# A change to a kernel

A Trainium2 kernel in raw Bass. Each change is traced through the code before it is run; then its result is given, and at the end why.

## The inputs

The reference program's inputs, by name, type and shape:

~~~text
x: float32 [16, 128, 256]
ctx_1024: float32 [16, 128, 128]
fside_BxSx2_0: float32 [16, 128, 2]
L0_attn_Wi: float32 [256, 256]
L0_attn_Wf: float32 [256, 256]
L0_attn_Wg: float32 [256, 256]
L0_attn_Wo: float32 [256, 256]
L0_attn_g_norm_weight: float32 [256]
L0_xattn_Wq: float32 [256, 256]
L0_xattn_Wkv: float32 [128, 512]
L0_xattn_Wout: float32 [256, 256]
L0_xattn_bout: float32 [256]
L0_ffn_w_gate: float32 [1024, 256]
L0_ffn_w_up: float32 [1024, 256]
L0_ffn_w_down: float32 [256, 1024]
~~~

## The kernel

This version passes the check below. Parts that the changes do not touch are left out, as marked.

~~~python
from contextlib import ExitStack
import concourse.bass as bass
from concourse import mybir
ALU = mybir.AluOpType
ACT = mybir.ActivationFunctionType
AX = mybir.AxisListType
F32 = mybir.dt.float32
F16 = mybir.dt.float16
P = 128
EPS = 1e-5
QMAX = 127.0
ROUND = 1536.0
def wait(eng, sem, value):
    if isinstance(value, int) and value <= 0:
        return
    eng.wait_ge(sem, value)
class Pipeline:
    def __init__(self, n, stages, unroll, first):
        self.n, self.stages, self.unroll, self.first = n, stages, unroll, first
    def at(self, step, s, only=None, **more):
        step(s % self.unroll, *[s - k if 0 <= s - k < self.n and (only is None or k in only) else None
                                for k in range(self.stages)], **more)
    def loop(self, eng, step):
        with eng.Fori(self.first, self.n // self.unroll) as turn:
            for u in range(self.unroll):
                step(u, *[turn * self.unroll + (u - k) for k in range(self.stages)])
def mixer_layer(nc, ctx, res, x, weights, gnw, B, S, D):
    G = 2
    NG = B // G
    DC = D // P
    GP = G * DC
    X, QS, region_w, region_g, ident, ident16, ones, K, psum, psum16, WqS, boutS, wmean = res
    ROOT = D ** -0.5
    I_, F_, G_, O_ = range(4)
    def sb(name, shape, dt=F32):
        return ctx.enter_context(nc.sbuf_tensor(name, shape, dt))
    def sem(name):
        return ctx.enter_context(nc.semaphore(name))
    n_w = 4 * DC * D
    W = region_w[:, 0:n_w].rearrange("p (n c d) -> p n c d", n=4, c=DC)
    Wlow = region_w[:, n_w:n_w + n_w // 2].bitcast(F16).rearrange("p (n c d) -> p n c d", n=4, c=DC)
    Wter = sb("Wter", [P, 4, DC, D], F16)
    WT = sb("WT", [P, DC, 4, D], F16)
# ... lines 44 to 48 left out
    junk = sb("junk", [P, 3, G, D], F16)
# ... lines 50 to 52 left out
    U = sb("U", [P, G, D], F16); XT = sb("XT", [P, G, DC, P], F16)
# ... lines 54 to 60 left out
    UO = sb("UO", [P, G, D], F16); OT = sb("OT", [P, G, DC, P], F16)
    Y = X; X1 = X
# ... lines 63 to 90 left out
    def span(t):
        return slice(t * G, (t + 1) * G) if isinstance(t, int) else bass.ds(t * G, G)
    def one(t, b):
        return slice(t * G + b, t * G + b + 1) if isinstance(t, int) else bass.ds(t * G + b, 1)
# ... lines 95 to 98 left out
    def loads(sp):
        for n, w in enumerate(weights):
            sp.dma_start(W[:, n], w.rearrange("(c p) d -> p c d", p=P)).then_inc(w_in[n], 16)
        sp.dma_start(gn[:], gnw.rearrange("(c p) -> p c", p=P), allow_slow_non_contiguous=True).then_inc(gn_in, 16)
        for n in range(4):
            sp.dma_start(X[:, 4 * n:4 * n + 4, :],
                         x[4 * n:4 * n + 4].rearrange("b s d -> s b d")).then_inc(x_in[n], 16)
    def gpsimd(pool):
# ... lines 107 to 111 left out
        nc.gpsimd.affine_select(out=ident[:], in_=ones[:], compare_op=ALU.is_equal, fill=0.0, base=0,
# ... lines 113 to 151 left out
    def scalar(act):
# ... lines 153 to 157 left out
        def step(_, f, m, b, c, d, e):
# ... lines 159 to 175 left out
            if e is not None:
                act.wait_ge(q_done, e + 1)
                act.activation(flat(QS[:, span(e), :]), flat(ps_y), ACT.Copy).then_inc(Q_done, 1)
            if m is not None:
                act.activation(flat(GG[:, span(m), :]), flat(ps_g), ACT.Copy)
# ... lines 181 to 194 left out
            if d is not None:
                act.wait_ge(x1T_done, d + 1)
                wait(act, q_done, d)
                act.activation(X1T[:], ps_x1t, ACT.Copy).then_inc(X1T_done, 1)
        return step
    def vector(dve):
        dve.wait_ge(consts, 2)
        dve.tensor_copy(ident16[:], ident[:]).then_inc(consts, 1)
        dve.wait_ge(gn_in, 16)
        for c in range(DC):
            dve.tensor_scalar(gn_diag[:, c], ident[:], gn[:, c:c + 1], None, ALU.mult).then_inc(diag_done, 1)
# ... lines 206 to 221 left out
        def step(_, f, m, b, c, d, e):
            if f is not None:
                wait(dve, xT_done, f)
                for k in range(G):
                    ins = dve.tensor_scalar(U[:, k], tile(X, f, k), xq[:, one(f, k)], ROUND, ALU.mult, ALU.add)
# ... lines 227 to 251 left out
            if b is not None:
                dve.wait_ge(oo_done, b + 1)
                dve.tensor_reduce(oabs[:, span(b)], GG[:, span(b), :], AX.X, ALU.max,
# ... lines 255 to 282 left out
            if c is not None:
                dve.wait_ge(y_done, c + 1)
                for k in range(G):
                    ins = dve.scalar_tensor_tensor(out=tile(Y, c, k), in0=ps_y[:, k], scalar=do[:, one(c, k)],
                                                   in1=tile(X, c, k), op0=ALU.mult, op1=ALU.add,
# ... lines 288 to 290 left out
    def tensor(pe):
# ... lines 292 to 304 left out
        def step(_, f, m, b, c, d, e):
# ... lines 306 to 331 left out
            if m is not None:
                pe.wait_ge(tanh_done, m + 1)
                wait(pe, ft_done, m)
                for j in range(DC):
                    for k in range(G):
                        ins = pe.transpose(ps_tf[:, j * G + k], TF[:, k, j * P:(j + 1) * P], ident[:])
# ... lines 338 to 340 left out
                for j in range(DC):
                    for k in range(G):
                        ins = pe.transpose(ps_ni[:, j * G + k], NI[:, k, j * P:(j + 1) * P], ident[:])
# ... lines 344 to 363 left out
            if d is not None:
# ... lines 365 to 368 left out
                for k in range(G):
                    for j in range(DC):
                        ins = pe.transpose(ps_x1t[:, k, j], X1S[:, k, j * P:(j + 1) * P], ident[:])
# ... lines 372 to 383 left out
    def group(n):
        return slice(4 * n, 4 * n + 4)
    def x_squares(act, n):
        act.wait_ge(x_in[n], 16)
        for b in range(4 * n, 4 * n + 4):
            ins = act.activation(GG[:, b, :], X[:, b, :], ACT.Square, scale=ROOT, accum_out=xsq[:, b:b + 1])
# ... lines 390 to 396 left out
    def x_scales(dve, n):
        g, s = group(n), 5 * n
        dve.wait_ge(x_in[n], 16)
        dve.tensor_reduce(xabs[:, g], X[:, g, :], AX.X, ALU.max, apply_absolute_value=True).then_inc(xscale_done, 1)
# ... lines 401 to 414 left out
    return dict(x_squares=x_squares, x_rms=x_rms, x_scales=x_scales, loads=loads, gpsimd=gpsimd, scalar=scalar, vector=vector, tensor=tensor,
                steps=Pipeline(NG, 6, 1, 5), NG=NG, Q_done=Q_done, x1_done=x1_done, uo_done=uo_done,
# ... lines 417 to 426 left out
def attention_tables(nc, ctx, res, ctx_in, pos, Wq, Wkv, Wout, bout, B, S, D, HD):
    WqS, WkvS, WoutS, boutS, qcos, qsin, kcos, ksin, exp_scale, region_t = res
    PD = pos.shape[2]
    NF = HD // PD // 2
    A = B * PD * NF
    CD = ctx_in.shape[2]
    def sb(name, shape, dt=F32):
        return ctx.enter_context(nc.sbuf_tensor(name, shape, dt))
    def sem(name):
        return ctx.enter_context(nc.semaphore(name))
    ctx_all = region_t[:].rearrange("p (b d) -> p b d", b=B)
    pos_all = sb("pos_all", [P, B * PD])
    big = sb("big", [P, 3]); bigall = sb("bigall", [P, 3])
    sg = sb("sg", [P, 8])
    arg = sb("arg", [P, 2, A]); turns = sb("turns", [P, 2, A]); turns_i = sb("turns_i", [P, 2, A])
    arg1 = sb("arg1", [P, 2, A]); arg2 = sb("arg2", [P, 2, A]); arg3 = sb("arg3", [P, 2, A])
    sc = sb("sc", [P, 2, A])
    attn_in = sem("attn_in"); pos_in = sem("pos_in")
    big_done = sem("big_done"); bigall_done = sem("bigall_done"); step_done = sem("step_done")
    arg_done = sem("arg_done"); sin_done = sem("sin_done")
    tables_done = sem("tables_done")
    def load_positions(sp):
        sp.dma_start(pos_all[:].rearrange("p (b a) -> p b a", a=PD), pos.rearrange("b s a -> s b a")).then_inc(pos_in, 16)
    def loads(sp):
        sp.dma_start(WqS[:], Wq.rearrange("(c p) d -> p c d", p=P)).then_inc(attn_in, 16)
        sp.dma_start(boutS[:], bout.rearrange("(a d) -> a d", a=1).broadcast_to([P, D])).then_inc(attn_in, 16)
        sp.dma_start(WkvS[:], Wkv).then_inc(attn_in, 16)
        sp.dma_start(ctx_all[:], ctx_in.rearrange("b s d -> s b d")).then_inc(attn_in, 16)
        sp.dma_start(WoutS[:], Wout.rearrange("(c p) d -> p c d", p=P)).then_inc(attn_in, 16)
    def gpsimd(pool):
        pool.wait_ge(big_done, 3)
        nc.gpsimd.partition_all_reduce(bigall[:], big[:], P, bass.bass_isa.ReduceOp.max).then_inc(bigall_done, 1)
    def angles(dve):
        dve.wait_ge(pos_in, 16)
# ... lines 461 to 474 left out
        dve.scalar_tensor_tensor(out=arg2[:], in0=turns_i[:], scalar=TWO_PI_HI - TWO_PI, in1=arg1[:], op0=ALU.mult,
                                 op1=ALU.add).then_inc(step_done, 1)
        dve.wait_ge(step_done, NF + 5)
        dve.tensor_scalar(arg3[:], arg2[:], PI_BELOW, -PI_BELOW, ALU.min, ALU.max).then_inc(arg_done, 1)
    def factors(dve):
        dve.wait_ge(attn_in, 5 * 16)
        dve.tensor_reduce(big[:, 0:1], WqS[:], AX.XY, ALU.max, apply_absolute_value=True).then_inc(big_done, 1)
        dve.tensor_reduce(big[:, 1:2], WkvS[:, 0:D], AX.X, ALU.max, apply_absolute_value=True).then_inc(big_done, 1)
        dve.tensor_reduce(big[:, 2:3], ctx_all[:], AX.XY, ALU.max, apply_absolute_value=True).then_inc(big_done, 1)
        dve.wait_ge(bigall_done, 1)
        dve.tensor_scalar(sg[:, 0:1], bigall[:, 0:1], D / QK_TOP, 1e-30, ALU.mult, ALU.max)
# ... lines 486 to 490 left out
        dve.scalar_tensor_tensor(out=exp_scale[:], in0=sg[:, 0:1], scalar=float(HD) ** -0.5, in1=sg[:, 2:3],
# ... lines 492 to 498 left out
        for f, cos, sin in ((3, qcos, qsin), (4, kcos, ksin)):
            dve.tensor_scalar(cos[:], sc[:, 1], sg[:, f:f + 1], None, ALU.mult)
            pairs = sin[:].rearrange("p (a e) -> p a e", e=2)
            dve.tensor_scalar(pairs[:, :, 0], sc[:, 0], sg[:, f + 2:f + 3], None, ALU.mult)
            ins = dve.tensor_scalar(pairs[:, :, 1], sc[:, 0], sg[:, f:f + 1], None, ALU.mult)
        ins.then_inc(tables_done, 1)
    def scalar(act):
        act.wait_ge(arg_done, 1)
        act.activation(sc[:], arg3[:], ACT.Sin).then_inc(sin_done, 1)
    return dict(load_positions=load_positions, loads=loads, gpsimd=gpsimd, angles=angles, factors=factors,
                scalar=scalar, tables_done=tables_done, attn_in=attn_in)
def attention_layer(nc, ctx, res, ctx_in, B, S, D, H, HD):
    X1, QS, region_k, region_g, region_t, ident, ident16, K, psum, psum16, WkvS, WoutS, qcos, qsin, kcos, ksin, exp_scale = res
    DC = D // P
    R = P // 4
    NT = H // 4
    NCH = 4
    HC = H // NCH
    NA = HD // 2
    NB = 4
    def sb(name, shape, dt=F32):
        return ctx.enter_context(nc.sbuf_tensor(name, shape, dt))
    def sem(name):
        return ctx.enter_context(nc.semaphore(name))
    CS = [sb(f"CS{i}", [P, P]) for i in range(2)]
    CT = sb("CT", [P, P])
    KS = sb("KS", [P, D])
    V = [region_g[:, i * H * R:(i + 1) * H * R].rearrange("p (h r) -> p h r", r=R) for i in range(NB)]
# ... lines 527 to 549 stand in the diff
    AT_done = sem("AT_done"); aT_done = sem("aT_done"); ATT_done = sem("ATT_done"); y_done = sem("y2_done")
    Y_done = sem("Y2_done"); mean_done = sem("mean2_done"); var_done = sem("var2_done"); t1_done = sem("t12_done")
    rstd_done = sem("rstd2_done")
    ps_L = psum[:, 0:2, :].rearrange("p b (h k) -> p b h k", k=P)
    ps_P = psum[:, 2:4, :].rearrange("p b (h k) -> p b h k", k=P)
    ps_T = psum16[:, 4, :].rearrange("p (t k) -> p t k", k=P)
    ps_m = psum16[0:H, 4, 0:P]
    ps_kv = psum[:, 5, :]
    ps_c = psum[:, 5, 0:P]
    ps_v = psum[:, 6, :].rearrange("p (n q) -> p n q", q=P)
    ps_po = psum[:, 7, :]
    ps_heads = psum[:, 7, :].rearrange("p (h r) -> p h r", r=R // 2)
    ps_at = psum[:, 7, 0:D].rearrange("p (c q) -> p c q", q=P)
# ... lines 563 to 568 stand in the diff
                i = ph % 2
                wait(sp, cT_done, t0 - 1)
                sp.dma_start(CS[i][:], ctx_in[t0]).then_inc(c_in[i], 16)
            if t3 is not None:
                i = (ph - 3) % NB
                sp.wait_ge(MT_done, t3 + 1)
                for j in range(4):
                    sp.dma_start(QT[i][R * j + 3 * HD:R * j + 3 * HD + 1, :, :],
                                 MT[NT * j:NT * j + NT, :]).then_inc(shift_in, 16)
        return step
    def gpsimd(pool):
# ... lines 580 to 582 left out
        nc.gpsimd.memset(KA[:], 0.0).then_inc(filled, 1)
        pool.wait_ge(filled, 1)
        nc.gpsimd.memset(KA[:, :, 3 * HD:3 * HD + 1], SHIFT_ROW).then_inc(filled, 1)
# ... lines 586 to 594 left out
        def step(ph, t0, t1_, t2, t3, t4, t5):
            if t0 is not None:
                wait(pool, q2_done, t0)
                rotate(QS[:, t0, :], qcos, qsin, t0, rqA, rqB, RQ, rq_prod, rq_done)
# ... lines 599 to 607 left out
            if t0 is not None:
                pool.wait_ge(k1_done, t0 + 1)
                wait(pool, kT_done, t0)
                nc.gpsimd.tensor_tensor(KA[:, :, HD:2 * HD], RK[:].rearrange("p (h d) -> p h d", d=HD),
                                        KA[:, :, 0:HD], ALU.subtract).then_inc(k2_done, 1)
# ... lines 613 to 617 left out
            if t0 is not None:
                pool.wait_ge(q1_done, t0 + 1)
                wait(pool, qT_done, t0)
                nc.gpsimd.tensor_tensor(QA[:, :, 2 * HD:3 * HD], RQ[:].rearrange("p (h d) -> p h d", d=HD),
                                        QA[:, :, 0:HD], ALU.subtract).then_inc(q2_done, 1)
        return step
    def scalar(act):
        def step(ph, t0, t1_, t2, t3, t4, t5, after_exp=None):
            def exp(t, c):
                if t is None:
                    return
                act.wait_ge(LT_done, NCH * t + c + 1)
                wait(act, pv_done, NCH * t + c - 1)
                act.activation(PB[c % 2][:], ps_P, ACT.Exp, scale=exp_scale[:, 0:1]).then_inc(exp_done, 1)
            if t0 is not None:
                act.wait_ge(cT_done, t0 + 1)
                wait(act, kv_done, t0)
                act.activation(CT[:], ps_c, ACT.Copy).then_inc(CT_done, 1)
            exp(t4, 2)
# ... lines 637 to 645 stand in the diff
                wait(act, rk_prod, t0)
                act.activation(KS[:], ps_kv[:, 0:D], ACT.Copy).then_inc(K_done, 1)
            if t4 is not None:
                act.wait_ge(pv_done, NCH * t4 + NCH)
                wait(act, poT_done, t4)
                act.activation(PO[:], ps_v, ACT.Copy).then_inc(PO_done, 1)
            if after_exp is not None:
# ... lines 653 to 662 stand in the diff
                wait(act, var_done, t5)
                act.activation(junk[:], Y[:, t5, :], ACT.Square, bias=nmean_r[:, col(t5)], scale=D ** -0.5,
                               accum_out=yvar[:, col(t5)]).then_inc(var_done, 1)
            if t4 is not None:
                act.wait_ge(aT_done, t4 + 1)
                wait(act, y_done, t4)
                act.activation(ATT[:], ps_at, ACT.Copy).then_inc(ATT_done, 1)
            exp(t3, 1)
        return step
    def vector(dve):
        dve.wait_ge(filled, 2)
        def step(ph, t0, t1_, t2, t3, t4, t5):
            def rowmax(c):
                if t2 is None:
                    return
# ... lines 678 to 693 stand in the diff
                wait(dve, AT_done, t4)
                dve.reciprocal(rs[:], ps_heads[:, :, HD]).then_inc(rs_done, 1)
            if t4 is not None:
                dve.wait_ge(rs_done, t4 + 1)
                wait(dve, aT_done, t4)
                dve.tensor_tensor(AT[:], ps_heads[:, :, 0:HD], rs[:].unsqueeze(2).broadcast_to([P, H, HD]),
                                  ALU.mult).then_inc(AT_done, 1)
            if t1_ is not None:
                dve.wait_ge(qT_done, t1_ + 1)
                dve.tensor_copy(QT[(ph - 1) % NB][:], ps_T).then_inc(QT_done, 1)
            rowmax(3)
            if t0 is not None:
                dve.wait_ge(rk_done, t0 + 1)
                wait(dve, kT_done, t0)
                ka = KA[:].rearrange("p h (r d) -> p h r d", d=HD)
                dve.tensor_copy(ka[:, :, 0:3:2], RK[:].rearrange("p (h d) -> p h d", d=HD).unsqueeze(2)
                                .broadcast_to([P, H, 2, HD])).then_inc(k1_done, 1)
            if t2 is not None:
                dve.wait_ge(max_done, NCH * t2 + NCH)
                wait(dve, mT_done, t2)
                dve.tensor_scalar(MN[:], M[:], -1.0 / SHIFT_ROW, None, ALU.mult).then_inc(mn_done, 1)
            if t5 is not None:
                dve.wait_ge(rstd_done, t5 + 1)
                dve.tensor_scalar(X2[:, t5, :], Y[:, t5, :], nmean[:, col(t5)], rstd[:, col(t5)], ALU.add,
                                  ALU.mult).then_inc(X2_done, 1)
# ... lines 719 to 722 left out
            if t0 is not None:
                dve.wait_ge(rq_done, t0 + 1)
                wait(dve, qT_done, t0)
                dve.tensor_copy(QA[:, :, 0:2 * HD].rearrange("p h (r d) -> p h r d", r=2),
                                RQ[:].rearrange("p (h d) -> p h d", d=HD).unsqueeze(2).broadcast_to([P, H, 2, HD])).then_inc(q1_done, 1)
            if t2 is not None:
                dve.wait_ge(mT_done, t2 + 1)
                wait(dve, shift_in, 64 * t2)
                dve.tensor_copy(MT[:], ps_m).then_inc(MT_done, 1)
        return step
    def tensor(pe):
        def step(ph, t0, t1_, t2, t3, t4, t5, after_exp=None):
            def logits(c):
                if t2 is None:
                    return
# ... lines 738 to 749 stand in the diff
                    return
                i = (ph - lag) % NB
# ... lines 752 to 761 stand in the diff
                    return
                if c == 0:
                    pe.wait_ge(V_done, t + 1)
                    wait(pe, PO_done, t)
                pe.wait_ge(exp_done, NCH * t + c + 1)
                for e in range(2):
                    for g in range(4):
                        h = HC * c + 2 * g + e
                        ins = pe.matmul(ps_v[R * g:R * g + R, c], V[(ph - lag) % NB][:, h],
                                        PB[c % 2][:, g // 2, 2 * (g % 2) + e],
                                        start=(e == 0), stop=(e == 1), tile_position=(0, R * g))
                ins.then_inc(pv_done, 1)
            logits(0)
            if t0 is not None:
                pe.wait_ge(c_in[ph % 2], 16 * (t0 // 2 + 1) if isinstance(t0, int) else (t0 + 2 - ph % 2) * 8)
                wait(pe, V_done, t0)
                pe.transpose(ps_c, CS[ph % 2][:], ident[:]).then_inc(cT_done, 1)
            logitsT(t4, 4, 2)
            values(t4, 4, 1)
            if t1_ is not None:
                pe.wait_ge(k2_done, t1_ + 1)
                wait(pe, MT_done, t1_ - 1)
                ka = KA[:].rearrange("p h r -> p (h r)")
                for n in range(NT):
                    ins = pe.transpose(ps_T[:, n], ka[:, n * P:(n + 1) * P], ident16[:])
                ins.then_inc(kT_done, 1)
# ... lines 788 to 790 left out
            if t0 is not None:
                pe.wait_ge(CT_done, t0 + 1)
                pe.matmul(ps_kv, CT[:], WkvS[:], start=True, stop=True).then_inc(kv_done, 1)
            logits(2)
            values(t4, 4, 3)
            if after_exp is not None:
                after_exp()
# ... lines 798 to 805 stand in the diff
                ins.then_inc(qT_done, 1)
            if t4 is not None:
                pe.wait_ge(PO_done, t4 + 1)
                wait(pe, Y_done, t4)
                for n in range(NCH):
                    ins = pe.transpose(ps_po[:, n * P:(n + 1) * P], PO[:, n], ident[:])
                ins.then_inc(poT_done, 1)
# ... lines 813 to 821 stand in the diff
            if t4 is not None:
                pe.wait_ge(ATT_done, t4 + 1)
                for n in range(DC):
                    ins = pe.matmul(ps_y, ATT[:, n], WoutS[:, n], start=(n == 0), stop=(n == DC - 1))
                ins.then_inc(y_done, 1)
            if t2 is not None:
                pe.wait_ge(mn_done, t2 + 1)
# ... lines 829 to 831 left out
        return step
    def fill_values(pool, i):
# ... lines 834 to 845 stand in the diff
    DC, IC = D // P, I // P
    n_w = 3
    size = IC * D
    NT = 2 * n_w
    def sb(name, shape, dt=F32):
        return ctx.enter_context(nc.sbuf_tensor(name, shape, dt))
    def sem(name):
        return ctx.enter_context(nc.semaphore(name))
    raw = region_k[:, 0:n_w * size].rearrange("p (n k) -> p n k", n=n_w)
    low = region_k[:, n_w * size:n_w * size + size // 2].bitcast(F16)
    ter = region_w[:, 0:n_w * size // 2].bitcast(F16).rearrange("p (n k) -> p n k", n=n_w)
    wabs = sb("fwabs", [P, n_w]); thr = sb("fthr", [P, n_w]); nthr = sb("fnthr", [P, n_w])
    w_in = [sem(f"fw_in{n}") for n in range(n_w)]
    abs_done = sem("abs_done"); tot_done = sem("tot_done"); mean_done = sem("fmean_done"); thr_done = sem("fthr_done")
    low_done = sem("low_done"); ter_done = sem("ter_done"); T_done = sem("T_done"); WT_done = sem("fWT_done")
    WT2_done = sem("fWT2_done")
    ps_t = [psum16[:, 2 + b % 2, :] for b in range(NT)]
    ps_tot = psum[:, 7, 0:n_w]
    def loads(sp):
        for n, w in enumerate((w_gate, w_up, w_down)):
            sp.dma_start(raw[:, n].rearrange("p (c d) -> p c d", c=w.shape[0] // P),
# ... lines 867 to 871 left out
    def total(pe):
        pe.wait_ge(abs_done, n_w)
        pe.matmul(ps_tot, ones[:], wabs[:], start=True, stop=True).then_inc(tot_done, 1)
        pe.wait_ge(mean_done, 1)
    def thresholds(dve):
        dve.wait_ge(tot_done, 1)
        dve.tensor_scalar(wmean[:, 4:4 + n_w], ps_tot, 1.0 / (D * I), EPS, ALU.mult, ALU.add).then_inc(mean_done, 1)
        dve.wait_ge(mean_done, 1)
        dve.tensor_scalar(thr[:], wmean[:, 4:4 + n_w], 0.5, None, ALU.mult)
        dve.tensor_scalar(nthr[:], wmean[:, 4:4 + n_w], -0.5, None, ALU.mult).then_inc(thr_done, 1)
        dve.wait_ge(thr_done, 1)
    def ternary(dve, n):
        wait(dve, ter_done, n)
        dve.tensor_scalar(low, raw[:, n], nthr[:, n:n + 1], None, ALU.is_lt).then_inc(low_done, 1)
        dve.wait_ge(low_done, n + 1)
        dve.scalar_tensor_tensor(out=ter[:, n], in0=raw[:, n], scalar=thr[:, n:n + 1], in1=low,
                                 op0=ALU.is_gt, op1=ALU.subtract).then_inc(ter_done, 1)
    def transposes(pe, n):
        pe.wait_ge(ter_done, n_w)
# ... lines 891 to 904 left out
    def second_bank(act, n):
        act.wait_ge(T_done, 2 * n + 2)
        act.activation(FW[:, 2 * n + 1], ps_t[1], ACT.Copy).then_inc(WT2_done, 1)
    return dict(loads=loads, magnitudes=magnitudes, total=total, thresholds=thresholds, ternary=ternary,
                transposes=transposes, first_bank=first_bank, second_bank=second_bank, n_w=n_w,
                ter_done=ter_done, WT_done=WT_done, WT2_done=WT2_done)
def ffn_layer(nc, ctx, res, out, B, S, D, I):
    X2, region_q, region_g, FW, ident16, K, wmean, psum, psum16 = res
    DC, IC = D // P, I // P
# ... lines 914 to 917 left out
    def sb(name, shape, dt=F32):
        return ctx.enter_context(nc.sbuf_tensor(name, shape, dt))
    def sem(name):
        return ctx.enter_context(nc.semaphore(name))
# ... lines 922 to 924 left out
    U = sb("FU", [P, D], F16); XT = sb("FXT", [P, DC, P], F16)
    SG = region_q[:, 0:I]
    HH = region_q[:, I:3 * I].rearrange("p (b i) -> p b i", b=2)
    UH = region_q[:, 3 * I:3 * I + I // 2].bitcast(F16)
    HT = region_g[:, I:2 * I].bitcast(F16).rearrange("p (b c q) -> p b c q", b=2, q=P)
# ... lines 930 to 934 left out
    junk = region_g[:, 0:D // 2].bitcast(F16)
# ... lines 936 to 948 left out
    def col(t):
        return slice(t, t + 1) if isinstance(t, int) else bass.ds(t, 1)
    def half(n):
        return slice(n * HI, n * HI + HI)
    def sync(sp):
        with sp.Fori(0, B) as t:
            sp.wait_ge(out_done, t + 1)
            sp.dma_start(out[t], OUT[:, t, :]).then_inc(stored, 16)
        sp.wait_ge(stored, 16 * B)
    def gpsimd(pool):
        def step(ph, t0_, t1_, t2, t3, t4, t5, t6):
            if t2 is not None:
                n = 4 * t2
                pool.wait_ge(habs_done, t2 + 1)
                nc.gpsimd.tensor_tensor(t0[:, 0:1], habs[:, col(t2)], us[:, col(t2)], ALU.mult).then_inc(chain, 1)
# ... lines 964 to 969 left out
                nc.gpsimd.tensor_tensor(hs[:, col(t2)], t0[:, 2:3], wmean[:, DOWN:DOWN + 1], ALU.mult)
                pool.wait_ge(chain, n + 4)
                nc.gpsimd.tensor_tensor(hq[:, col(t2)], t0[:, 3:4], us[:, col(t2)], ALU.mult).then_inc(hscale_done, 1)
# ... lines 973 to 983 left out
    def scalar(act):
        def step(ph, t0_, t1_, t2, t3, t4, t5, t6):
            if t1_ is not None:
                for n in range(2):
                    act.wait_ge(gate_done[n], t1_ + 1)
                    wait(act, hh_done[n], t1_)
                    act.activation(SG[:, half(n)], ps_gate[n], ACT.Silu,
# ... lines 991 to 996 left out
            if t3 is not None:
                act.wait_ge(hT_done, t3 + 1)
                wait(act, y_done, t3 - 1)
                act.activation(HT[:, (ph + 1) % 2], ps_hT, ACT.Copy, bias=-ROUND).then_inc(HT_done, 1)
            if t2 is not None:
                act.wait_ge(hscale_done, t2 + 1)
                wait(act, hT_done, t2)
                act.activation(UH[:], HH[:, ph], ACT.Copy, bias=ROUND, scale=hq[:, col(t2)]).then_inc(uh_done, 1)
        return step
    def vector(dve):
        def step(ph, t0_, t1_, t2, t3, t4, t5, t6):
# ... lines 1008 to 1014 left out
            if t1_ is not None:
                hh = HH[:, (ph + 1) % 2]
                for n in range(2):
# ... lines 1018 to 1020 left out
                    dve.tensor_tensor(hh[:, half(n)], SG[:, half(n)], ps_up[n], ALU.mult).then_inc(hh_done[n], 1)
# ... lines 1022 to 1026 left out
            if t1_ is not None:
                for n in range(2):
                    dve.wait_ge(hh_done[n], t1_ + 1)
                dve.tensor_reduce(habs[:, col(t1_)], hh, AX.X, ALU.max,
# ... lines 1031 to 1036 left out
    def tensor(pe):
        def step(ph, t0_, t1_, t2, t3, t4, t5, t6):
            if t1_ is not None:
                pe.wait_ge(XT_done, t1_ + 1)
                for n in range(2):
                    for psx, w, free, done in ((ps_gate, gateT, sg_done, gate_done), (ps_up, upT, hh_done, up_done)):
                        wait(pe, free[n], t1_)
                        for c in range(DC):
                            ins = pe.matmul(psx[n], XT[:, c], w[c][:, half(n)], start=(c == 0), stop=(c == DC - 1))
# ... lines 1046 to 1058 left out
            if t4 is not None:
                pe.wait_ge(HT_done, t4 + 1)
                wait(pe, Y_done, t4)
                for c in range(IC):
                    ins = pe.matmul(ps_y, HT[:, ph, c], downT[:, c], start=(c == 0), stop=(c == IC - 1))
                ins.then_inc(y_done, 1)
        return step
    def scales(dve, group, lo, hi):
        t = slice(lo, hi)
        dve.tensor_reduce(xabs[:, t], X2[:, t, :], AX.X, ALU.max, apply_absolute_value=True).then_inc(scales_done, 1)
# ... lines 1069 to 1076 left out
    return dict(sync=sync, gpsimd=gpsimd, scalar=scalar, vector=vector, tensor=tensor, scales=scales,
                steps=Pipeline(B, 7, 2, 3))
# ... lines 1079 to 1086 left out
def decoder_layer(nc, x, ctx_in, pos, Wi, Wf, Wg, Wo, gnw, Wq, Wkv, Wout, bout, w_gate, w_up, w_down, out):
    B, S, D = x.shape
    H = 32
    HD = D // H
    I = w_gate.shape[0]
    assert S == P and ctx_in.shape[2] == P
    with ExitStack() as ctx:
        def sb(name, shape, dt=F32):
            return ctx.enter_context(nc.sbuf_tensor(name, shape, dt))
        DC = D // P
        X = sb("X", [P, B, D])
        region_q = sb("region_q", [P, B * D])
        region_k = sb("region_k", [P, 3 * 2 * I + I])
# ... lines 1100 to 1102 left out
        QS = region_q[:].rearrange("p (b d) -> p b d", b=B)
        ident = sb("ident", [P, P]); ident16 = sb("ident16", [P, P], F16); ones = sb("ones", [P, P])
        K = Constants(sb, B)
        wmean = sb("wmean", [P, 8])
        WqS = sb("WqS", [P, DC, D]); WkvS = sb("WkvS", [P, 2 * D]); WoutS = sb("WoutS", [P, DC, D])
        boutS = sb("boutS", [P, D])
        qcos = sb("qcos", [P, B * HD // 2]); qsin = sb("qsin", [P, B * HD]); kcos = sb("kcos", [P, B * HD // 2])
        ksin = sb("ksin", [P, B * HD]); exp_scale = sb("exp_scale", [P, 1])
        FW = sb("FW", [P, 6, I], F16)
        psum = ctx.enter_context(nc.psum_tensor("psum", [P, 8, 512], F32))
        psum16 = psum[:].bitcast(F16)
        tables = attention_tables(nc, ctx, (WqS, WkvS, WoutS, boutS, qcos, qsin, kcos, ksin, exp_scale, region_t),
                                  ctx_in, pos, Wq, Wkv, Wout, bout, B, S, D, HD)
        mixer = mixer_layer(nc, ctx, (X, QS, region_w, region_g, ident, ident16, ones, K, psum, psum16, WqS, boutS,
                                      wmean), x, (Wi, Wf, Wg, Wo), gnw, B, S, D)
        attn = attention_layer(nc, ctx, (X, QS, region_k, region_g, region_t, ident, ident16, K, psum, psum16, WkvS,
                                         WoutS, qcos, qsin, kcos, ksin, exp_scale), ctx_in, B, S, D, H, HD)
        ffw = ffn_weights(nc, ctx, (FW, region_k, region_w, ident16, ones, wmean, psum, psum16), w_gate, w_up, w_down,
                          D, I)
        ffn = ffn_layer(nc, ctx, (X, region_q, region_g, FW, ident16, K, wmean, psum, psum16), out, B, S, D, I)
# ... lines 1123 to 1130 left out
        NG, NCH = mixer["NG"], attn["NCH"]
        with nc.Block() as block:
            @block.sync
            def _(sp):
                tables["load_positions"](sp)
                mixer["loads"](sp)
                tables["loads"](sp)
                ffw["loads"](sp)
                step = attn["sync"](sp)
                for s in range(A_LOOP):
                    attn["steps"].at(step, s)
                attn["steps"].loop(sp, step)
                for s in range(A_END, A_ALL):
                    attn["steps"].at(step, s)
                ffn["sync"](sp)
            @block.gpsimd
# ... lines 1147 to 1153 stand in the diff
                    if s == 0:
                        mixer["x_rms"](pool, 1)
                    if s == 1:
                        mixer["x_rms"](pool, 2)
                    if s == 2:
                        mixer["x_rms"](pool, 3)
                    if s == 1:
                        tables["gpsimd"](pool)
                    if s == 2:
                        pool.wait_ge(tables["attn_in"], 5 * 16)
                mixer["steps"].loop(pool, mix)
                for k in range(2):
                    pool.wait_ge(mixer["uo_done"], 2 * k + 2)
                    attn["fill_values"](pool, k)
                mixer["steps"].at(mix, M_END)
                for k in range(BESIDE):
                    mixer["steps"].at(mix, M_END + 1 + k)
                    if k < 2:
                        pool.wait_ge(mixer["uo_done"], 2 * (k + 2) + 2 if k == 0 else NG)
                        attn["fill_values"](pool, k + 2)
                    if k == 0:
# ... lines 1175 to 1182 stand in the diff
                attn["steps"].loop(pool, att)
                feed = ffn["gpsimd"](pool)
                for s in range(A_END, A_ALL):
# ... lines 1186 to 1194 left out
            def _(act):
                act.preload_act_table_set("silu_and_others")
                mix = mixer["scalar"](act)
                tables["scalar"](act)
                mixer["x_squares"](act, 0)
                for s in range(mixer["steps"].first):
# ... lines 1201 to 1207 left out
                    if s < 2:
                        ffw["magnitudes"](act, s)
                    if s == 1:
                        ffw["magnitudes"](act, 2)
                mixer["steps"].loop(act, mix)
                mixer["steps"].at(mix, M_END)
                act.preload_act_table_set("exp_and_others")
                att = attn["scalar"](act)
# ... lines 1216 to 1227 stand in the diff
                feed = ffn["scalar"](act)
                def silu_table():
                    act.preload_act_table_set("silu_and_others")
                for s in range(A_END, A_ALL):
                    attn["steps"].at(att, s, after_exp=silu_table if s == LAST_EXP else None)
                    if s == LAST_EXP:
                        act.wait_ge(attn["rq_done"], B)
# ... lines 1235 to 1242 left out
            def _(dve):
                tables["angles"](dve)
                mix = mixer["vector"](dve)
                for s in range(mixer["steps"].first):
# ... lines 1247 to 1253 left out
                    if s == 1:
                        tables["factors"](dve)
                    if s == 2:
                        ffw["thresholds"](dve)
                    if s == 3:
                        ffw["ternary"](dve, 0)
                    if s == 4:
                        ffw["ternary"](dve, 1)
                        ffw["ternary"](dve, 2)
                mixer["steps"].loop(dve, mix)
                mixer["steps"].at(mix, M_END)
                att = attn["vector"](dve)
# ... lines 1266 to 1275 stand in the diff
                feed = ffn["vector"](dve)
                for s in range(A_END, A_ALL):
                    attn["steps"].at(att, s)
                    if s >= A_ALL - BESIDE:
                        dve.wait_ge(attn["rq_done"], B)
                        ffn["steps"].at(feed, s - (A_ALL - BESIDE))
                    if s == A_END + 1:
                        dve.wait_ge(attn["X2_done"], 1 * B // 4)
                        ffn["scales"](dve, 0, 0 * B // 4, 1 * B // 4)
                    if s == A_END + 2:
                        dve.wait_ge(attn["X2_done"], 3 * B // 4)
                        ffn["scales"](dve, 1, 1 * B // 4, 3 * B // 4)
                dve.wait_ge(attn["X2_done"], 4 * B // 4)
# ... lines 1289 to 1295 left out
            def _(pe):
                mix = mixer["tensor"](pe)
                for s in range(mixer["steps"].first):
                    mixer["steps"].at(mix, s)
                    if s == 2:
                        ffw["total"](pe)
                    if s == 3:
                        pe.wait_ge(tables["attn_in"], 5 * 16)
                mixer["steps"].loop(pe, mix)
                mixer["steps"].at(mix, M_END)
                att = attn["tensor"](pe)
                banks = mixer["banks_read"]
                pe.wait_ge(banks["i"], NG)
                pe.wait_ge(banks["g"], NG)
                for k in range(BESIDE):
                    mixer["steps"].at(mix, M_END + 1 + k)
                    ffw["transposes"](pe, k)
# ... lines 1313 to 1321 left out
                pe.wait_ge(ffw["WT_done"], ffw["n_w"])
                pe.wait_ge(ffw["WT2_done"], ffw["n_w"])
                pe.wait_ge(banks["h"], NG)
                pe.wait_ge(banks["x1T"], NG)
                pe.wait_ge(banks["y"], NG)
                pe.wait_ge(banks["q"], NG)
                for s in range(BESIDE, A_LOOP):
                    attn["steps"].at(att, s)
                attn["steps"].loop(pe, att)
                feed = ffn["tensor"](pe)
                GATE_UP = 1
                def gate_up():
                    pe.wait_ge(attn["max_done"], NCH * B)
                    pe.wait_ge(attn["exp_done"], NCH * B)
                    ffn["steps"].at(feed, GATE_UP, only=(GATE_UP,))
                for s in range(A_END, A_ALL):
                    attn["steps"].at(att, s, after_exp=gate_up if s == LAST_EXP else None)
                    if s == A_ALL - BESIDE:
                        pe.wait_ge(attn["MT_done"], B)
                    if s == A_ALL - BESIDE + 2:
                        pe.wait_ge(attn["V_done"], B)
# ... lines 1343 to 1369 left out
~~~

## The check

Each version is built for the chip and then run in the instruction-level simulator with its race detector on. The run must end, and the outputs must be finite and agree with the reference within bounds. A version can fail by a data race, a semaphore race, a deadlock, NaN or inf, wrong values, a read of memory that it has not written, or a refusal by the build. The simulator fills memory that was never written with NaN and refuses most reads of bytes that still belong to an earlier tile.

## Change 1, to the kernel above

~~~diff
--- before.py
+++ after.py
@@ -527,23 +527,22 @@
     rqA = sb("rqA", [P, D]); rqB = sb("rqB", [P, D]); rkA = sb("rkA", [P, D]); rkB = sb("rkB", [P, D])
     RQ = sb("RQ", [P, D]); RK = sb("RK", [P, D])
     QA = sb("QA", [P, H, R], F16); KA = sb("KA", [P, H, R], F16)
-    nq, nk = NT * P // 2, NT * 4 * P // 2
+    nq = NT * P // 2
     QT = [region_t[:, i * nq:(i + 1) * nq].bitcast(F16).rearrange("p (n q) -> p n q", q=P) for i in range(NB)]
-    kt_space = [sb(f"kt{i}", [P, nk])[:] for i in range(NB - 1)] + [region_k[:, 0:nk]]
-    KT = [space.bitcast(F16).rearrange("p (n j q) -> p n j q", j=4, q=P) for space in kt_space]
+    KT = [sb(f"kt{i}", [P, NT, P], F16) for i in range(NB)]
     M = sb("M", [P, 4, NT]); MN = sb("MN", [P, 4, NT], F16); MT = sb("MT", [H, P], F16)
     PB = [sb(f"PB{i}", [P, 2, HC // 2, P]) for i in range(2)]
     PO = sb("PO", [P, NCH, P]); rs = sb("rs", [P, H]); AT = sb("AT", [P, H, HD]); ATT = sb("ATT", [P, DC, P])
     Y = X1; X2 = X1
     ysum = sb("y2sum", [P, B]); nmean = sb("n2mean", [P, B]); yvar = sb("y2var", [P, B])
     rstd = sb("r2std", [P, B]); nmean_r = sb("n2mean_r", [P, B]); t1 = sb("t12", [P, 1]); junk = sb("junk2", [P, D], F16)
-    filled = sem("filled"); V_filled = sem("V_filled"); KT_filled = sem("KT_filled"); X2_done = sem("X2_done")
+    filled = sem("filled"); V_filled = sem("V_filled"); X2_done = sem("X2_done")
     c_in = [sem(f"c_in{i}") for i in range(2)]
     cT_done = sem("cT_done"); CT_done = sem("CT_done"); kv_done = sem("kv_done"); K_done = sem("K_done"); V_done = sem("V_done")
     rq_prod = sem("rq_prod"); rq_done = sem("rq_done"); rk_prod = sem("rk_prod"); rk_done = sem("rk_done")
     q1_done = sem("q1_done"); k1_done = sem("k1_done"); q2_done = sem("q2_done"); k2_done = sem("k2_done")
     kT_done = sem("kT_done"); qT_done = sem("qT_done"); QT_done = sem("QT_done")
-    KT_low_done = sem("KT_low_done"); KT_high_done = sem("KT_high_done")
+    KT_done = sem("KT_done")
     L_done = sem("L_done"); max_done = sem("max_done"); mn_done = sem("mn_done"); mT_done = sem("mT_done")
     MT_done = sem("MT_done"); shift_in = sem("shift_in"); LT_done = sem("LT_done"); exp_done = sem("exp_done")
     pv_done = sem("pv_done"); PO_done = sem("PO_done"); poT_done = sem("poT_done"); rs_done = sem("rs_done")
@@ -563,6 +562,8 @@
     ps_y = psum[:, 7, 0:D]
     def col(t):
         return slice(t, t + 1) if isinstance(t, int) else bass.ds(t, 1)
+    def slots(c):
+        return 4 * (c // 2), 2 * (c % 2)
     def sync(sp):
         def step(ph, t0, t1_, t2, t3, t4, t5):
             if t0 is not None:
@@ -637,9 +638,7 @@
             if t1_ is not None:
                 act.wait_ge(kT_done, t1_ + 1)
                 wait(act, LT_done, NCH * (t1_ - 3))
-                for j in range(2, 4):
-                    ins = act.activation(KT[(ph - 1) % NB][R * j:R * j + R, :, j], ps_T[R * j:R * j + R], ACT.Copy)
-                ins.then_inc(KT_high_done, 1)
+                act.activation(KT[(ph - 1) % NB][:], ps_T, ACT.Copy).then_inc(KT_done, 1)
             exp(t4, 3)
             if t0 is not None:
                 act.wait_ge(kv_done, t0 + 1)
@@ -653,10 +652,14 @@
                 after_exp()
             if t0 is not None:
                 vt = V[ph][:].rearrange("p (g e) r -> p g (e r)", e=2)
-                vs = ps_kv[:, D:2 * D].rearrange("p (g e d) -> p g e d", e=2, d=HD)
+                vs = ps_kv[:, D:2 * D].rearrange("p (h d) -> p h d", d=HD)
+                vs = vs.rearrange("p (a g e k) d -> p a k g e d", a=2, e=2, k=4)
+                pairs = vt.rearrange("p (a k g) r -> p a k g r", a=2, k=4)
                 wait(act, pv_done, NCH * (t0 - 3))
-                act.activation(vt[:, :, 0:HD], vs[:, :, 0], ACT.Copy)
-                act.activation(vt[:, :, R + R // 2:R + R // 2 + HD], vs[:, :, 1], ACT.Copy).then_inc(V_done, 1)
+                for half in range(2):
+                    act.activation(pairs[:, half, :, :, 0:HD], vs[:, half, :, :, 0], ACT.Copy)
+                    ins = act.activation(pairs[:, half, :, :, R + R // 2:R + R // 2 + HD], vs[:, half, :, :, 1], ACT.Copy)
+                ins.then_inc(V_done, 1)
             exp(t3, 0)
             if t5 is not None:
                 act.wait_ge(mean_done, t5 + 1)
@@ -678,16 +681,10 @@
                 dve.wait_ge(L_done, NCH * t2 + c + 1)
                 if c == 0:
                     wait(dve, mn_done, t2)
-                dve.tensor_reduce(M[:, :, 2 * c:2 * c + 2].rearrange("p j n -> p n j"), ps_L, AX.X,
-                                  ALU.max).then_inc(max_done, 1)
+                n, j = slots(c)
+                dve.tensor_reduce(M[:, j:j + 2, n:n + 4], ps_L, AX.X, ALU.max).then_inc(max_done, 1)
             rowmax(0)
             rowmax(1)
-            if t1_ is not None:
-                dve.wait_ge(kT_done, t1_ + 1)
-                wait(dve, LT_done, NCH * (t1_ - 3))
-                for j in range(2):
-                    ins = dve.tensor_copy(KT[(ph - 1) % NB][R * j:R * j + R, :, j], ps_T[R * j:R * j + R])
-                ins.then_inc(KT_low_done, 1)
             rowmax(2)
             if t4 is not None:
                 dve.wait_ge(poT_done, t4 + 1)
@@ -738,12 +735,14 @@
                 i = (ph - 2) % NB
                 if c == 0:
                     pe.wait_ge(QT_done, t2 + 1)
-                    pe.wait_ge(KT_low_done, t2 + 1)
-                    pe.wait_ge(KT_high_done, t2 + 1)
+                    pe.wait_ge(KT_done, t2 + 1)
                 wait(pe, max_done, NCH * t2 + c)
-                for b in range(2):
-                    n = 2 * c + b
-                    ins = pe.matmul(ps_L[:, b], QT[i][:, n], KT[i][:, n], start=True, stop=True)
+                n, j = slots(c)
+                for k in range(4):
+                    for b in range(2):
+                        rows = slice(R * (j + b), R * (j + b) + R)
+                        ins = pe.matmul(ps_L[:, b, k], QT[i][rows, n + k], KT[i][rows, n + k], start=True, stop=True,
+                                        tile_position=(R * (j + b), 0))
                 ins.then_inc(L_done, 1)
             def logitsT(t, lag, c):
                 if t is None:
@@ -752,10 +751,12 @@
                 if c == 0:
                     pe.wait_ge(shift_in, 64 * t + 64)
                 wait(pe, exp_done, NCH * t + c)
-                for b in range(2):
-                    for j in range(4):
-                        n = 2 * c + b
-                        ins = pe.matmul(ps_P[:, b, j], KT[i][:, n, j], QT[i][:, n], start=True, stop=True)
+                n, j = slots(c)
+                for k in range(4):
+                    for b in range(2):
+                        rows = slice(R * (j + b), R * (j + b) + R)
+                        ins = pe.matmul(ps_P[:, b, k], KT[i][rows, n + k], QT[i][rows, n + k], start=True, stop=True,
+                                        tile_position=(R * (j + b), 0))
                 ins.then_inc(LT_done, 1)
             def values(t, lag, c):
                 if t is None:
@@ -798,8 +799,7 @@
             logitsT(t3, 3, 0)
             if t1_ is not None:
                 pe.wait_ge(q2_done, t1_ + 1)
-                pe.wait_ge(KT_low_done, t1_ + 1)
-                pe.wait_ge(KT_high_done, t1_ + 1)
+                pe.wait_ge(KT_done, t1_ + 1)
                 qa = QA[:].rearrange("p h r -> p (h r)")
                 for n in range(NT):
                     ins = pe.transpose(ps_T[:, n], qa[:, n * P:(n + 1) * P], ident16[:])
@@ -813,9 +813,9 @@
             logits(3)
             if t4 is not None:
                 pe.wait_ge(AT_done, t4 + 1)
-                at = AT[:].rearrange("p h d -> p (h d)")
+                at = AT[:].rearrange("p (a k i) d -> p a i k d", a=DC, k=4)
                 for n in range(DC):
-                    ins = pe.transpose(ps_at[:, n], at[:, n * P:(n + 1) * P], ident[:])
+                    ins = pe.transpose(ps_at[:, n], at[:, n], ident[:])
                 ins.then_inc(aT_done, 1)
             values(t3, 3, 0)
             logitsT(t3, 3, 1)
@@ -834,12 +834,8 @@
         nc.gpsimd.memset(V[i], 0.0).then_inc(V_filled, 1)
         pool.wait_ge(V_filled, 2 * i + 1)
         nc.gpsimd.memset(V[i].rearrange("p (g e) r -> p g (e r)", e=2)[:, :, HD:2 * R:R + R // 2], 1.0).then_inc(V_filled, 1)
-    def fill_keys(buffers):
-        for i in buffers:
-            nc.gpsimd.memset(kt_space[i], 0.0).then_inc(KT_filled, 1)
     return dict(sync=sync, gpsimd=gpsimd, scalar=scalar, vector=vector, tensor=tensor, fill_values=fill_values,
-                fill_keys=fill_keys, steps=Pipeline(B, 6, NB, 2), NCH=NCH, V_filled=V_filled,
-                KT_filled=KT_filled, X2_done=X2_done, rq_done=rq_done, MT_done=MT_done, max_done=max_done,
+                steps=Pipeline(B, 6, NB, 2), NCH=NCH, V_filled=V_filled, X2_done=X2_done, rq_done=rq_done, MT_done=MT_done, max_done=max_done,
                 exp_done=exp_done, V_done=V_done, PO_done=PO_done)
 def ffn_weights(nc, ctx, res, w_gate, w_up, w_down, D, I):
     FW, region_k, region_w, ident16, ones, wmean, psum, psum16 = res
@@ -1147,7 +1143,6 @@
             def _(pool):
                 mix = mixer["gpsimd"](pool)
                 att = attn["gpsimd"](pool)
-                attn["fill_keys"]((0, 1, 2))
                 mixer["x_rms"](pool, 0)
                 for s in range(mixer["steps"].first):
                     mixer["steps"].at(mix, s)
@@ -1175,8 +1170,6 @@
                         pool.wait_ge(tables["tables_done"], 1)
                     pool.wait_ge(mixer["Q_done"], k // 2 + 1)
                     attn["steps"].at(att, k)
-                pool.wait_ge(ffw["ter_done"], ffw["n_w"])
-                attn["fill_keys"]((3,))
                 pool.wait_ge(mixer["Q_done"], NG)
                 for s in range(BESIDE, A_LOOP):
                     attn["steps"].at(att, s)
@@ -1216,12 +1209,10 @@
                 for k in range(BESIDE):
                     mixer["steps"].at(mix, M_END + 1 + k)
                     act.wait_ge(attn["V_filled"], 2 * k + 2)
-                    act.wait_ge(attn["KT_filled"], 2)
                     attn["steps"].at(att, k)
                     ffw["second_bank"](act, k)
                 mixer["steps"].at(mix, M_END + 1 + BESIDE)
                 act.wait_ge(attn["V_filled"], 2 * BESIDE + 2)
-                act.wait_ge(attn["KT_filled"], 4)
                 for s in range(BESIDE, A_LOOP):
                     attn["steps"].at(att, s)
                 attn["steps"].loop(act, att)
@@ -1266,10 +1257,8 @@
                 for k in range(BESIDE):
                     mixer["steps"].at(mix, M_END + 1 + k)
                     ffw["first_bank"](dve, k)
-                    dve.wait_ge(attn["KT_filled"], 2)
                     attn["steps"].at(att, k)
                 dve.wait_ge(mixer["x1_done"], NG)
-                dve.wait_ge(attn["KT_filled"], 4)
                 for s in range(BESIDE, A_LOOP):
                     attn["steps"].at(att, s)
                 attn["steps"].loop(dve, att)
~~~

### Trace

1. Hunks in order.
 - Attention buffers: `nk`, `kt_space` and the block-diagonal `KT` go. `KT` becomes four `[P, NT, P]` F16 tensors, and `region_k` is no longer used for keys.
 - Semaphores: `KT_filled`, `KT_low_done` and `KT_high_done` go; `KT_done` comes.
 - `slots(c)` is added.
 - ACT: one copy of `ps_T` (bank 4) into `KT`; the V write from bank 5 is split into four permuted copies.
 - DVE: `rowmax` writes another part of `M`; its `KT` copies go.
 - PE: `logits` (banks 0, 1) and `logitsT` (banks 2, 3) use 32-row tiles; the Q transposes wait on `KT_done`; the `AT` transposes read a permuted view.
 - `fill_keys`, its calls and all `KT_filled` waits go, with Pool's `ter_done` wait.

2. Sizes. `region_k` has `3 * 2 * I + I` columns, and the FFN takes `n_w * size + size // 2` of it with `size = IC * D`. Hence `IC * D = 2 * I`, which gives DC = 2, D = 256, HD = 8. Then R = 32, NT = 8, HC = 8. Key space was three private 8 KiB buffers per partition; it is now four of 2 KiB, so SBUF use shrinks.

3. Does `KT` have unwritten bytes now that the fills are gone? `psum16[:, 4, :]` holds 1024 F16 values, viewed as [128, 8, 128]. `act.activation(KT[(ph - 1) % NB][:], ps_T, ACT.Copy)` writes all of the same-shaped tensor. The eight K transposes fill all of `ps_T`. `KA` is memset to 0.0, so rows 25 to 31 of each head are zero. The old zero blocks kept heads apart in a 128-row contraction; each new matmul contracts only `rows`, one head's 32 partitions, so no zero block is needed.

4. Which head goes where? c=0 gives n=0, j=0; c=1 gives 0, 2; c=2 gives 4, 0; c=3 gives 4, 2. Output `[b, k]` holds head 4(n+k)+j+b. For c=1, b=1, k=2, this is head 11. All 32 heads appear once. `M[:, j:j + 2, n:n + 4]` is [128, 2, 4], matching the reduction of `ps_L` over its last axis. `MT` row NT*j+n still goes by DMA to row 32j+24 of block n, so each shift reaches its own head.

5. Are the tiled operands legal? `QT[i][rows, n + k]` and `KT[i][rows, n + k]` are both [32, 128] F16, starting at partition 32(j+b), equal to the row in `tile_position=(R * (j + b), 0)`. Output starts at partition 0 and spans 128 fp32 columns, inside one bank. The Trainium skill's TensorE page requires this agreement at 0/32/64/96; it holds, 96 included.

6. Can two row tiles write one bank together? The Trainium skill's PSUM page warns of exactly that collision. Inside `logits(0)`, bank 0 receives only row tile 0 and bank 1 only row tile 1, for all four k. `logits(1)` switches bank 0 to row tile 2, but first waits `max_done >= 4*t2 + 1`. `rowmax(0)` supplies that after `L_done`, and the increment sits on the last matmul. PE matmuls complete in program order, so every earlier write is finished. At t2=5, c=0 the wait is 20, covering tile 4's last reduction. `logitsT` has the same shape with `exp_done >= 4*t + c`: `logitsT(t3, 3, 0)` waits for all four exponentials of the preceding tile. Each matmul is its own `start`/`stop` group, so clearing the bank's bits loses no partial sum.

7. Does V follow the new head order? `values` uses slot 8c+2g+e with `PB[:, g // 2, 2 * (g % 2) + e]`. With b=g//2 and k=2(g%2)+e, the slot is 8c+4b+k and must hold head 16(c//2)+2(c%2)+b+4k. In the write, `pairs` index (a, k', g', e') is slot 16a+4k'+2g'+e', and `vs` is head 16a+8g'+4e'+k'. For slot 13: a=0, k'=3, g'=0, e'=1, head 7. From `values`, c=1, b=1, k=1 gives 2+1+4 = 7. For slot 31 both give 31. The destination columns 0..7 and 48..55 of each pair leave the ones at 8 and 56 intact. Each copy is partition plus [4, 2, 8] on both sides, within the 4-D operand form. `V_done` sits on the last of four copies on a FIFO engine, and reuse still waits `pv_done >= 4*(t0-3)`.

8. Is the output order undone? `ps_heads` index is the slot, so `AT[:, s]` holds slot s. View `(a k i) d -> p a i k d` with a=2, k=4, i=4 takes slot 16a+4k+i, whose head is 16a+4i+k. Order (a, i, k) is natural head order. For n=0, i=1, k=3: slot 13, head 7, agreeing with step 7. Rows of `ATT` therefore meet their rows of `WoutS`. The operand is [128, 4, 4, 8], 128 columns per partition through later dims. The Trainium skill does not say whether a transpose's builder checks the number of dims; nothing printed forbids it, and this remains a small open point.

9. Is `KT` reuse ordered? Tile t1 overwrites the slot of t1-4. ACT waits `LT_done >= 4*(t1-3)`, exactly tile t1-4's fourth `logitsT`; its `logits` precede on PE. For t1=4 the wait is 4. Readers wait `KT_done >= t2 + 1`. `ps_T` is overwritten by Q transposes only after `KT_done >= t1 + 1`, so ACT's read of bank 4 has ended.

10. Did a removed DVE wait cover something else? DVE's `QT` copy still waits `qT_done >= t1 + 1`. Those transposes follow on PE all `logitsT` of tile t1-4, which themselves waited for `shift_in`, so both old readers and the shift DMA are ordered. `KA` reuse keeps `wait(dve, kT_done, t0)`. DVE no longer copies rows 0 to 63 of `ps_T` into `KT`.

11. Did Pool's `ter_done` wait matter? It guarded the memset of `region_k[:, 0:nk]`; keys no longer lie there. The ACT V writes still wait `V_filled`, and the first `QT` writes follow DVE's own read of `ctx_all` in `factors`. No other attention use of `region_k` is printed.

12. Can the single copy stall? ACT reaches it after `exp(t4, 2)`; PE issues `logitsT(t4, 4, 2)` before the K transposes, so that exp can run. PE then waits `KT_done` only before Q transposes. ACT's old high copy stood at the same point, and DVE lost an obligation. Lines 788 to 790 are left out; nothing is assumed of them. In the first trips `t2` is None until step 2, so steps 0 and 1 issue no logits to banks 0 and 1.

13. Weighing: head permutation, tile positions, banks and reuse counts all close. The riskiest new access is the row-tiled writing of banks 0 and 1, closed by `wait(pe, max_done, NCH * t2 + c)` together with one row tile per bank. What remains is builder acceptance of the permuted `AT` transpose operand. The forecast is that the version passes.

Verdict before the run: it passes the check (chance of passing: 85 in 100).

### Result

The version was refused by the build.

~~~text
AssertionError: matmul: the stationary operand (lhsT) lowers to [[256, 128], [8, 4], [32, 4], [1, 8]], which must be a [K, M] pattern with exactly one free dimension (got 4 dims including the partition dim); slice or rearrange lhsT so its free dims merge (the compiler back end: "RHS AP can only have one free dimension")
  line 1284, in decoder_layer: @block.tensor
  line 1318, in _: attn["steps"].at(att, s)
  line 21, in at: step(s % self.unroll, *[s - k if 0 <= s - k < self.n and (only is None or k in only) else None
  line 818, in step: ins = pe.transpose(ps_at[:, n], at[:, n], ident[:])
~~~

## Trying a fix

The message says that the stationary operand of `pe.transpose(ps_at[:, n], at[:, n], ident[:])` has four dims: `[256, 128]` is the partition dim, `[8, 4]` is `i`, `[32, 4]` is `k`, and `[1, 8]` is `d`. A matmul allows one free dim there. In the view `p (a k i) d -> p a i k d`, a step in `i` moves 8 elements and a step in `k` moves 32, so i, k and d cannot merge. The changed line `at = AT[:]...` set this off. A repair that leaves `WoutS` as it is must still put heads in natural order, but with columns for PE that form one free dim. The DVE multiply that fills `AT` can place slot 16a+4k+i at head 16a+4i+k; an extra copy would need another buffer. The other printed transposes take contiguous slices.

~~~diff
--- before.py
+++ after.py
@@ -694,6 +694,11 @@
                 dve.wait_ge(rs_done, t4 + 1)
                 wait(dve, aT_done, t4)
-                dve.tensor_tensor(AT[:], ps_heads[:, :, 0:HD], rs[:].unsqueeze(2).broadcast_to([P, H, HD]),
-                                  ALU.mult).then_inc(AT_done, 1)
+                for a in range(DC):
+                    hs = slice(a * H // DC, (a + 1) * H // DC)
+                    ins = dve.tensor_tensor(AT[:, hs, :].rearrange("p (i k) d -> p k i d", k=4),
+                                            ps_heads[:, hs, 0:HD].rearrange("p (k i) d -> p k i d", k=4),
+                                            rs[:, hs].rearrange("p (k i) -> p k i", k=4).unsqueeze(3)
+                                            .broadcast_to([P, 4, H // DC // 4, HD]), ALU.mult)
+                ins.then_inc(AT_done, 1)
             if t1_ is not None:
                 dve.wait_ge(qT_done, t1_ + 1)
@@ -814,7 +819,7 @@
             if t4 is not None:
                 pe.wait_ge(AT_done, t4 + 1)
-                at = AT[:].rearrange("p (a k i) d -> p a i k d", a=DC, k=4)
+                at = AT[:].rearrange("p h d -> p (h d)")
                 for n in range(DC):
-                    ins = pe.transpose(ps_at[:, n], at[:, n], ident[:])
+                    ins = pe.transpose(ps_at[:, n], at[:, n * P:(n + 1) * P], ident[:])
                 ins.then_inc(aT_done, 1)
             values(t3, 3, 0)
~~~

Each transpose now reads 128 contiguous columns, one free dim. Each DVE multiply covers 16 slots with three free dims, [4, 4, 8], and both halves write disjoint columns of `AT`. `AT_done` still rises once per tile, on the last multiply, so no count changes. New risks are the builder's handling of the permuted output and broadcast scalar view; the larger one is a later fault in the row-tiled matmuls or permuted V copies that the refusal hid. Chance of passing: 80 in 100.

The patched version passed the check.

The run confirms that the build takes the patched transposes and the two permuted multiplies, and that the outputs agree with the reference in the simulator; the patched version was not run on a chip. The patch cures the fault for the check. It adds no wait and keeps the change's tiling and its order of V. It gives up the permuted view on PE and adds one vector instruction: two multiplies per tile replace one.

## Why change 1 failed

The rule comes from the builder's message: the stationary operand of a matmul, and so the data operand of a PE transpose, may have one free dimension only. Counting 128 columns is not enough; each outer step must equal the inner step times the inner count. Before the change, the flattened view of `AT` in `(h d)` order met this, because each slice of P columns was one run. The patch keeps that run and puts the permutation in the multiply's output view.

On a chip. The build refuses this version, so no program exists and nothing reaches a chip.

The trace in hindsight. Step 8 went wrong. It reached the exact operand, "[128, 4, 4, 8], 128 columns per partition through later dims", then closed with "nothing printed forbids it". That treats an element count of 128 as enough and the absence of a rule as permission. The limit itself had to be known from the builder.

The printed code did show that this operand was new in kind. The other printed transposes take operands whose free dims form one run, such as `ka[:, n * P:(n + 1) * P]`, `qa[:, n * P:(n + 1) * P]` and `PO[:, n]`. Writing out the steps of the new view would have shown the difference.

Step 7's 4-D operand form concerns ACT copies and does not carry over to a PE stationary operand. Step 13 named builder acceptance as what remained, but ranked the row-tiled banks as the riskiest access. The head arithmetic of steps 4, 7 and 8 recounts correctly, and the patched version keeps the tiling of steps 5 and 6.

To carry over. When a change permutes the input view of a PE transpose or a matmul's lhsT, write out its [step, count] pairs and check that the free dims merge into one. A permutation that does not merge can be moved to the vector instruction that writes the operand, if its own access patterns have room for the dims.
